# Staging of the layer-1 attention pieces from the packed layout to the matmul operand rows, through a DRAM scratch

A Trainium2 kernel in raw Bass, reviewed for correctness before it was run.

## The reference

~~~python
import numpy as np
import jax
import jax.numpy as jnp
def _softmax(x, axis=-1):
    return jax.nn.softmax(x, axis=axis)
def _gelu(x):
    return jax.nn.gelu(x, approximate=True)
def _silu(x):
    return jax.nn.silu(x)
def _sigmoid(x):
    return jax.nn.sigmoid(x)
def _layernorm(x, axis=-1, eps=1e-05):
    m = jnp.mean(x, axis=axis, keepdims=True)
    v = jnp.var(x, axis=axis, keepdims=True)
    return (x - m) / jnp.sqrt(v + eps)
def _scatter_add(tgt, idx, src, axis=0):
    return tgt.at[idx].add(src)
def _segment_sum(src, seg, n):
    return jax.ops.segment_sum(src, seg, n)
kernel_name = 'mk_gnn_resnorm_d4_gnn_r64_1de653'
def setup_inputs(seed: int=0):
    np.random.seed(seed)
    _w = jnp.asarray
    def _rec_inputs():
        import jax
        import jax.numpy as jnp
        _gk = jax.random.key(seed)
        x = -0.0005121 + 1.001 * jax.random.normal(jax.random.fold_in(_gk, 1), (100000, 32), jnp.float32)
        src = jax.random.randint(jax.random.fold_in(_gk, 2), (25000,), 0, 100000, jnp.int32)
        dst = jax.random.randint(jax.random.fold_in(_gk, 3), (25000,), 0, 100000, jnp.int32)
        _o = jnp.argsort(dst, stable=True)
        src = src[_o]
        dst = dst[_o]
        edge_attr_16 = 0.000196303 + 1.00016 * jax.random.normal(jax.random.fold_in(_gk, 12), (25000, 16), jnp.float32)
        edge_attr_32 = -8.16379e-05 + 0.999858 * jax.random.normal(jax.random.fold_in(_gk, 13), (25000, 32), jnp.float32)
        edge_weight = jax.random.uniform(jax.random.fold_in(_gk, 15), (25000,), jnp.float32, 0.0, 1)
        return (x, src, dst, edge_attr_16, edge_attr_32, edge_weight)
    x, src, dst, edge_attr_16, edge_attr_32, edge_weight = _rec_inputs()
    def _L0_gnn_setup():
        import jax, jax.numpy as jnp
        import numpy as np
        N_NODES = 100000
        N_EDGES = 25000
        D_NODE = 32
        D_EDGE = 16
        D_HID = 64
        D_OUT = 32
        key = jax.random.key(seed)
        ks = jax.random.split(key, 7)
        x = jax.random.normal(ks[0], (N_NODES, D_NODE), dtype=jnp.float32)
        edge_index = jax.random.randint(ks[1], (2, N_EDGES), 0, N_NODES, dtype=jnp.int64)
        edge_attr = jax.random.normal(ks[2], (N_EDGES, D_EDGE), dtype=jnp.float32)
        W1 = jax.random.normal(ks[3], (D_NODE + D_EDGE, D_HID), dtype=jnp.float32) * (2.0 / (D_NODE + D_EDGE)) ** 0.5
        b1 = jnp.zeros((D_HID,), dtype=jnp.float32)
        W2 = jax.random.normal(ks[4], (D_HID, D_OUT), dtype=jnp.float32) * (2.0 / D_HID) ** 0.5
        b2 = jnp.zeros((D_OUT,), dtype=jnp.float32)
        return {'x': x, 'edge_index': edge_index, 'edge_attr': edge_attr, 'W1': W1, 'b1': b1, 'W2': W2, 'b2': b2}
    _L0_gnn_all = _L0_gnn_setup()
    _L0_gnn_in = {k: v for k, v in _L0_gnn_all.items() if k in ('W1', 'b1', 'W2', 'b2')}
    del _L0_gnn_all
    def _L1_gnn_setup():
        import jax, jax.numpy as jnp
        import numpy as np
        N_NODES = 50000
        DEG = 16
        N_HEAD = 4
        F_IN = 32
        F_OUT = 32
        key = jax.random.key(seed)
        k_h, k_w, k_fw, k_fb = jax.random.split(key, 4)
        h = jax.random.normal(k_h, (N_NODES, F_IN), dtype=jnp.float32)
        src = jnp.repeat(jnp.arange(N_NODES, dtype=jnp.int64), DEG)
        offs = (jnp.arange(DEG, dtype=jnp.int64) + 1) * 97
        dst = (src.reshape(N_NODES, DEG) + offs[None, :]).reshape(-1) % N_NODES
        edge_index = jnp.stack([src, dst], axis=0)
        gain = 1.414
        bound_w = gain * np.sqrt(6.0 / (F_IN + F_OUT))
        w = jax.random.uniform(k_w, (N_HEAD, F_IN, F_OUT), jnp.float32, -bound_w, bound_w)
        bound_fc = np.sqrt(1.0 / (2 * F_OUT))
        fc_w = jax.random.uniform(k_fw, (1, 2 * F_OUT), jnp.float32, -bound_fc, bound_fc)
        fc_b = jax.random.uniform(k_fb, (1,), jnp.float32, -bound_fc, bound_fc)
        bias = jnp.zeros((F_OUT,), jnp.float32)
        return {'h': h, 'edge_index': edge_index, 'w': w, 'fc_w': fc_w, 'fc_b': fc_b, 'bias': bias}
    _L1_gnn_all = _L1_gnn_setup()
    _L1_gnn_in = {k: v for k, v in _L1_gnn_all.items() if k in ('w', 'fc_w', 'fc_b', 'bias')}
    del _L1_gnn_all
    def _L2_gnn_setup():
        import jax, jax.numpy as jnp
        import numpy as np
        N_NODES = 100000
        N_EDGES = 25000
        F_IN = 32
        F_OUT = 32
        key = jax.random.key(seed)
        kx, kr, kc, kv, kw = jax.random.split(key, 5)
        x = jax.random.normal(kx, (N_NODES, F_IN), dtype=jnp.float32)
        rows = jnp.sort(jax.random.randint(kr, (N_EDGES,), 0, N_NODES, dtype=jnp.int64))
        cols = jax.random.randint(kc, (N_EDGES,), 0, N_NODES, dtype=jnp.int64)
        vals = jax.random.uniform(kv, (N_EDGES,), dtype=jnp.float32)
        weight = jax.random.normal(kw, (F_IN, F_OUT), dtype=jnp.float32) / np.sqrt(F_IN)
        return {'x': x, 'rows': rows, 'cols': cols, 'vals': vals, 'weight': weight}
    _L2_gnn_all = _L2_gnn_setup()
    _L2_gnn_in = {k: v for k, v in _L2_gnn_all.items() if k in ('weight',)}
    del _L2_gnn_all
    def _L3_gnn_setup():
        import jax, jax.numpy as jnp
        import numpy as np
        N_NODES = 100000
        N_EDGES = 50000
        D = 32
        N_LAYERS = 5
        def _gine_layer(x, edge_attr, src, dst, eps_l, W1_l, b1_l, W2_l, b2_l, n_nodes):
            msg = jax.nn.relu(x[src] + edge_attr)
            agg = jax.ops.segment_sum(msg, dst, num_segments=n_nodes)
            h = (1.0 + eps_l) * x + agg
            h = jax.nn.relu(h @ W1_l.T + b1_l)
            return h @ W2_l.T + b2_l
        key = jax.random.key(seed)
        ks = jax.random.split(key, 8)
        x = jax.random.normal(ks[0], (N_NODES, D), dtype=jnp.float32)
        edge_attr = jax.random.normal(ks[1], (N_EDGES, D), dtype=jnp.float32)
        edge_index = jax.random.randint(ks[2], (2, N_EDGES), 0, N_NODES, dtype=jnp.int64)
        eps = jnp.zeros((N_LAYERS,), dtype=jnp.float32)
        scale = 1.0 / np.sqrt(D)
        W1 = jax.random.normal(ks[3], (N_LAYERS, D, D), dtype=jnp.float32) * scale
        b1 = jax.random.normal(ks[4], (N_LAYERS, D), dtype=jnp.float32) * scale
        W2 = jax.random.normal(ks[5], (N_LAYERS, D, D), dtype=jnp.float32) * scale
        b2 = jax.random.normal(ks[6], (N_LAYERS, D), dtype=jnp.float32) * scale
        return {'x': x, 'edge_attr': edge_attr, 'eps': eps, 'W1': W1, 'b1': b1, 'W2': W2, 'b2': b2, 'edge_index': edge_index}
    _L3_gnn_all = _L3_gnn_setup()
    _L3_gnn_in = {k: v for k, v in _L3_gnn_all.items() if k in ('eps', 'W1', 'b1', 'W2', 'b2')}
    del _L3_gnn_all
    return {'x': x, 'src': src, 'dst': dst, 'edge_attr_16': edge_attr_16, 'edge_attr_32': edge_attr_32, 'edge_weight': edge_weight, 'L0_gnn_W1': _L0_gnn_in['W1'], 'L0_gnn_b1': _L0_gnn_in['b1'], 'L0_gnn_W2': _L0_gnn_in['W2'], 'L0_gnn_b2': _L0_gnn_in['b2'], 'L1_gnn_w': _L1_gnn_in['w'], 'L1_gnn_fc_w': _L1_gnn_in['fc_w'], 'L1_gnn_fc_b': _L1_gnn_in['fc_b'], 'L1_gnn_bias': _L1_gnn_in['bias'], 'L2_gnn_weight': _L2_gnn_in['weight'], 'L3_gnn_eps': _L3_gnn_in['eps'], 'L3_gnn_W1': _L3_gnn_in['W1'], 'L3_gnn_b1': _L3_gnn_in['b1'], 'L3_gnn_W2': _L3_gnn_in['W2'], 'L3_gnn_b2': _L3_gnn_in['b2']}
def reference(x, src, dst, edge_attr_16, edge_attr_32, edge_weight, L0_gnn_W1, L0_gnn_b1, L0_gnn_W2, L0_gnn_b2, L1_gnn_w, L1_gnn_fc_w, L1_gnn_fc_b, L1_gnn_bias, L2_gnn_weight, L3_gnn_eps, L3_gnn_W1, L3_gnn_b1, L3_gnn_W2, L3_gnn_b2):
    import jax
    import jax.numpy as jnp
    def _L0_gnn_ref(x, edge_index, edge_attr, W1, b1, W2, b2):
        import jax, jax.numpy as jnp
        import numpy as np
        N_NODES = 100000
        N_EDGES = 25000
        D_NODE = 32
        D_EDGE = 16
        D_HID = 64
        D_OUT = 32
        row, col = (edge_index[0], edge_index[1])
        inp = jnp.concatenate([x[col], edge_attr], axis=1)
        h = jax.nn.relu(inp @ W1 + b1)
        messages = h @ W2 + b2
        message = jax.ops.segment_sum(messages, row, num_segments=x.shape[0])
        return message
    def _L1_gnn_ref(h, edge_index, w, fc_w, fc_b, bias):
        import jax, jax.numpy as jnp
        import numpy as np
        N_NODES = 50000
        DEG = 16
        N_HEAD = 4
        F_IN = 32
        F_OUT = 32
        n_head, f_in, f_out = w.shape
        n = h.shape[0]
        src, dst = (edge_index[0], edge_index[1])
        hp = jnp.einsum('nf,hfo->hno', h, w)
        w_src = fc_w[0, :f_out]
        w_dst = fc_w[0, f_out:]
        a_src = jnp.einsum('hnf,f->hn', hp, w_src)
        a_dst = jnp.einsum('hnf,f->hn', hp, w_dst)
        e = a_src[:, src] + a_dst[:, dst] + fc_b[0]
        e = jax.nn.leaky_relu(e, negative_slope=0.2)
        seg_max = jax.ops.segment_max(e.T, src, num_segments=n)
        e = jnp.exp(e - seg_max.T[:, src])
        seg_sum = jax.ops.segment_sum(e.T, src, num_segments=n)
        att = e / seg_sum.T[:, src]
        msg = att[:, :, None] * hp[:, dst, :]
        agg = jax.vmap(lambda m: jax.ops.segment_sum(m, src, num_segments=n))(msg)
        out = agg.mean(axis=0) + bias
        return out
    def _L2_gnn_ref(x, rows, cols, vals, weight):
        import jax, jax.numpy as jnp
        import numpy as np
        N_NODES = 100000
        N_EDGES = 25000
        F_IN = 32
        F_OUT = 32
        gathered = x[cols] * vals[:, None]
        z = jax.ops.segment_sum(gathered, rows, num_segments=x.shape[0])
        return z @ weight
    def _L3_gnn_ref(x, edge_attr, eps, W1, b1, W2, b2, edge_index):
        import jax, jax.numpy as jnp
        import numpy as np
        N_NODES = 100000
        N_EDGES = 50000
        D = 32
        N_LAYERS = 5
        def _gine_layer(x, edge_attr, src, dst, eps_l, W1_l, b1_l, W2_l, b2_l, n_nodes):
            msg = jax.nn.relu(x[src] + edge_attr)
            agg = jax.ops.segment_sum(msg, dst, num_segments=n_nodes)
            h = (1.0 + eps_l) * x + agg
            h = jax.nn.relu(h @ W1_l.T + b1_l)
            return h @ W2_l.T + b2_l
        src = edge_index[0]
        dst = edge_index[1]
        n_nodes = x.shape[0]
        out = x
        for l in range(N_LAYERS):
            out = jax.nn.relu(_gine_layer(x, edge_attr, src, dst, eps[l], W1[l], b1[l], W2[l], b2[l], n_nodes))
        return out
    edge_index = jnp.stack([src, dst])
    x = _layernorm(x + _L0_gnn_ref(x, edge_index, edge_attr_16, L0_gnn_W1, L0_gnn_b1, L0_gnn_W2, L0_gnn_b2), axis=-1)
    x = _layernorm(x + _L1_gnn_ref(x, edge_index, L1_gnn_w, L1_gnn_fc_w, L1_gnn_fc_b, L1_gnn_bias), axis=-1)
    x = _layernorm(x + _L2_gnn_ref(x, src, dst, edge_weight, L2_gnn_weight), axis=-1)
    x = _layernorm(x + _L3_gnn_ref(x, edge_attr_32, L3_gnn_eps, L3_gnn_W1, L3_gnn_b1, L3_gnn_W2, L3_gnn_b2, edge_index), axis=-1)
    return x
_drawn_inputs = setup_inputs
def setup_inputs(seed=0):
    import zlib
    import numpy as np
    out = dict(_drawn_inputs(seed))
    spreads = {'L0_gnn_b1': (0.0, 0.342),
     'L0_gnn_b2': (0.0, 0.271),
     'L1_gnn_bias': (0.0, 0.1),
     'L3_gnn_eps': (0.0, 0.8)}
    factors = {'L1_gnn_fc_w': 3.234}
    for name, (base, spread) in spreads.items():
        noise = np.random.default_rng([zlib.crc32(name.encode()), seed]).standard_normal(out[name].shape)
        drawn = base * np.exp(spread * noise) if base else spread * noise
        out[name] = jnp.asarray(drawn.astype(out[name].dtype))
    for name, factor in factors.items():
        out[name] = (out[name] * factor).astype(out[name].dtype)
    return out
~~~

## The kernel before

This version passed the check below.

Parts that the change does not touch are left out, as marked.

~~~python
from contextlib import ExitStack
import concourse.bass as bass
from concourse import mybir
F32 = mybir.dt.float32
I32 = mybir.dt.int32
U8 = mybir.dt.uint8
I8 = mybir.dt.int8
BF16 = mybir.dt.bfloat16
ALU = mybir.AluOpType
ACT = mybir.ActivationFunctionType
AXX = mybir.AxisListType.X
P = 128
NODES, EDGES, F = 100000, 25000, 32
C = P // F
NT = -(-EDGES // (C * P))
J = NT * P
ROWS = C * J
KB = 7
NB = NT // KB
W = KB * P
SUB = 8
SW = J // SUB
HEADS = 4
PARTS = 3
HALF = 32768
SC = HALF // P
EP, ER = 125, 200
ATT = 16 + 32 + 1 + 1
ROW4 = 2 * F
NEG = -1.0e30
EPS = 1e-5
SPLIT, PAD, FAR = 51000.0, 110000.0, 30000.0
HID = 64
GINE = 1
NL = 3 + GINE
DJ = NODES // C
DW = 512
DR = DW // P
ND = -(-DJ // DW)
EARLY = 5
DL = 3
BG = 7
NW = 9 * C + 5
N_CONST = 12
assert SUB * HEADS == F and SW * SUB == J and NT % KB == 0 and ROWS % (P * BG) == 0
STEPS = {
    "turn_in": (1, 1, 0, 0, 0), "ln_rows": (2, 3, 1, 1, 0), "rows_out": (1, 1, 0, 0, 1), "ln": (2, 3, 1, 0, 0),
# ... lines 48 to 50 left out
D_PE, D_ACT, D_DVE, D_STEPS = 4, 12, 9, 10
def dense_order():
    order = []
    for k in range(D_STEPS * (-(-ND // DL)) + 6):
        for lane in range(DL):
            u, n = divmod(k - 3 * lane, D_STEPS)
            if u >= 0 and DL * u + lane < ND:
                order.append((DL * u + lane, n))
    return order
FILL = (0, 35, 7)
class Count:
    def __init__(self, pe=0, act=0, dve=0, load=0, store=0):
        self.pe, self.act, self.dve, self.load, self.store = pe, act, dve, load, store
def count_steps():
    before, now = {}, [(0,) * 5, (0,) * 5]
    def step(lane, kind, *key):
        assert key not in before
        before[key] = Count(*now[lane])
        now[lane] = tuple(a + b for a, b in zip(now[lane], STEPS[kind]))
    for b in range(NB):
        step(b % 2, "turn_in", "turn", 1, b)
    for L in range(3):
        if L == 1:
            step(0, "score", "score", 0)
        for b in range(SUB if L == 1 else NB):
            step(b % 2, ("edge", "attend", "scale")[L], "msg", L, b)
        before["sums", L] = Count(*now[1])
        for b in range(NB):
            step(b % 2, "rows_out", "table", L, b)
        if L == 0:
            for b in range(NB):
                step(b % 2, "turn_in", "turn", 0, b)
        before["back", L] = Count(*now[1])
        for b in range(NB):
            step(b % 2, "ln", "local", L, b)
        for b in range(NB):
            step(b % 2, "ln_rows", "other", L, b)
            if L == 2:
                step(b % 2, "to_row4", "to4", b)
                step(b % 2, "mlp", "last", 0, b)
                step(b % 2, "final", "final", 0, b)
    for b in range(NB):
        step(b % 2, "from_row4", "from4", b)
    before["sums", 3] = before["back", 3] = Count(*now[1])
    for b in range(NB):
        step(b % 2, "mlp", "last", 1, b)
        step(b % 2, "final", "final", 1, b)
    return before, now
def build(nc, x, src, dst, ea16, ea32, ew, w1a, b1a, w2a, b2a, watt, fcw, fcb, batt, wz, wzt, eps, wg, bg, out):
    ctx = ExitStack()
    with ctx:
        def sb(name, shape, dt=F32):
            return ctx.enter_context(nc.sbuf_tensor(name, shape, dt))
        def sem(name):
            return ctx.enter_context(nc.semaphore(name))
        def dram(name, shape, dt=F32):
            return nc.dram_tensor(name, shape, dt, kind="Internal").ap()
        attN = dram("attN", (EDGES, ATT))
        attS = dram("attS", (ROWS, ATT))
        row4 = dram("row4", (ROWS, ROW4))
        table = dram("table", (ROWS, F))
        upd = dram("upd", (ROWS, F))
        sorted_d = [dram(f"sorted{i}", (HALF + 2, 1)) for i in range(2)]
        list_d = dram("list", (HALF, 1))
        mask_d = [dram(f"mask{i}", (2, ROWS), U8) for i in range(2)]
        big = sb("big", [P, 4 * J])
        S, D, T1, T2 = (big[:, i * J:(i + 1) * J] for i in range(4))
        rest = sb("rest", [P, J])
        EA = rest[:, :]
        at = [0]
        def part(n):
            a = rest[:, at[0]:at[0] + n]
            at[0] += n
            assert at[0] <= J
            return a
        flips = part(16 * 2 * SC // 4).bitcast(I8).rearrange("p (k w) -> p k w", k=16)
        va, vb, t0, t1, t2, t3 = (part(2 * SC) for _ in range(6))
        srt = [part(SC), part(SC)]
        iop = part(SC)
        nat32, nat16, nat_w = big[0:EP, 0:6400], big[0:EP, 6400:9600], big[0:EP, 9600:9800]
        nat_dst, nat_src = (big[0:EP, a:a + 200].bitcast(I32) for a in (9800, 10000))
        index2, gray = (big[:, a:a + 2 * SC].bitcast(I32) for a in (10240, 10752))
        nat_att = big[0:EP, 2 * J:2 * J + ER * ATT]
        NS, NE, PF, QB = (sb(n, [P, J], U8) for n in ("not_start", "not_end", "first_seg", "last_seg"))
        RI = [sb(f"rows{i}", [P, W]) for i in range(2)]
        AB = [sb(f"arg{i}", [P, W]) for i in range(2)]
        HB = [sb(f"hid{i}", [P, W]) for i in range(2)]
        X3 = [sb(f"res{i}", [P, W]) for i in range(2)]
        RA = sb("edge_rows", [P, KB * C * ATT])
        mask8 = RA[:, 0:98].bitcast(U8).rearrange("p (m f) -> p m f", m=2)
        G = [RA[:, i * BG * F:(i + 1) * BG * F] for i in range(4)]
        ident = sb("ident", [P, P])
        center = sb("center", [P, P])
        mean = sb("mean", [P, P])
        shf = sb("shf", [P, P])
        shb = sb("shb", [P, P])
        ltri = part(P)
        wA = sb("wA", [P, 2, P])
        wE = sb("wE", [64, 2, P])
        wB = sb("wB", [P, 2, P])
        wH = sb("wH", [P, 4, P])
        wSc = rest[:, 0:2 * SUB * P].rearrange("p (s q m) -> p s q m", s=2, q=SUB)
        wSel = rest[0:PARTS * C * HEADS, 2 * SUB * P:2 * SUB * P + HEADS * P // 2].bitcast(BF16).rearrange("p (h m) -> p h m", h=HEADS)
        marks = rest[0:PARTS * C * HEADS, 3 * SUB * P:3 * SUB * P + C * HEADS]
        proj = sb("proj", [P, 2 * HEADS])
        e32, hm, hmt = sb("piece_marks", [P, F]), sb("head_marks", [P, HEADS]), sb("head_rows", [HEADS, P])
        ends, run = sb("ends", [P, 2 * F]), sb("running", [HEADS, 3 * F + 1])
        wZ = sb("wZ", [P, 2, P])
        wG = sb("wG", [P, 2 * GINE, P])
        wX = sb("wX", [P, GINE, P])
        cols = sb("cols", [P, 32])
        zero_c, eps_c, cb_c, fcb_c, b1a_c, b2a_c, batt_c = (cols[:, i:i + 1] for i in range(7))
        carry, ctmp, spare, eps2_c = (cols[:, i:i + 1] for i in range(7, 11))
        bg_c = cols[:, 11:11 + 2 * GINE]
        eps_g = cols[:, 21:21 + GINE]
        rs_c = cols[:, 26:28]
        cy_c = cols[:, 28:30]
        rm_c = cols[:, 30:32]
        fcr = sb("fcr", [P, 2 * F])
        cb_row = sb("cb_row", [P, F])
        wat = sb("wat", [P, 4 * F])
        wtmp = part(4 * F)
        packed = X3[0][:, 0:SW].bitcast(U8).rearrange("p (m w) -> p m w", m=4)
        ns8, ne8, pf8, qb8 = (packed[:, m, :] for m in range(4))
        sc_, mx_, tm_, sm_ = (T1[:, m * SW:(m + 1) * SW] for m in range(4))
        cut = T1[:, SW:SW + PARTS * SW // 2].bitcast(BF16).rearrange("p (a w) -> p a w", a=PARTS)
        parts = T1[0:PARTS * C * HEADS, 4 * SW:4 * SW + SUB * SW // 2].bitcast(BF16).rearrange("p (k w) -> p k w", k=SUB)
        rowb = X3[0][0:1, 0:2 * P + 1]
        sG, dG, jI = (sb(n, [P, C * NT], I32) for n in ("src_id", "dst_id", "src_row"))
        sU = sb("src_end", [P, C * NT], I32)
        dUI = sb("dst_end", [P, C * NT], I32)
        home, frm = sb("home", [P, C * NT], I32), sb("from", [P, C * NT], I32)
        pos1, eid = sb("position", [P, C * NT], I32), sb("edge_id", [P, C * NT], I32)
        eI = frm
        ps = [[ctx.enter_context(nc.psum_tensor(f"ps{l}{u}", [P, 1024], F32)) for u in range(2)] for l in range(2)]
        pi = ps[1][1]
        pc = ps[1][1][:, W:W + P]
        dR, dA, dH, dX = ([S[:, (4 * l + i) * DW:(4 * l + i + 1) * DW] for l in range(DL)] for i in range(4))
        dP = [[(ps[0][0], ps[0][1], ps[1][0])[l][:, u * DW:(u + 1) * DW] for u in range(2)] for l in range(DL)]
        inv = sb("inverse", [P, max(DL * 4 * DR, 2 * KB * C)])
        consts = sem("consts")
        w_zero = sem("weights_cleared")
        w_in = sem("weights_in")
        src_in = sem("src_in")
        nat_in = sem("natural_in")
        nat_rows = sem("natural_rows")
        attn_out = sem("attn_out")
        ready = sem("weights_ready")
        wz_mm = sem("wz_mm")
        turn_rdy, turned = sem("turn_ready"), sem("turned")
        small_rdy, small_mm = sem("small_ready"), sem("small_mm")
        dchain = sem("dve_chain")
        srt_rdy = sem("sorted_ready")
        srt_out = sem("sorted_out")
        nb_in = sem("neighbours_in")
        pieces_in = sem("pieces_in")
        mask_rdy, mask_out, mask_in = sem("mask_ready"), sem("mask_out"), sem("mask_in")
        idx_rdy = sem("index_ready")
        pool_ok = sem("pool_chain")
        ga = [sem("att_rows0"), sem("att_rows1")]
        dcol = sem("dst_col")
        atts_out = [sem("atts_out0"), sem("atts_out1")]
        gx = [sem("x_src_rows"), sem("x_dst_rows")]
        pe_n = [sem("pe_lane0"), sem("pe_lane1")]
        act_n = [sem("act_lane0"), sem("act_lane1")]
        dve_n = [sem("dve_lane0"), sem("dve_lane1")]
        ld_n = [sem("load_lane0"), sem("load_lane1")]
        st_n = [sem("store_lane0"), sem("store_lane1")]
        ra_in = sem("edge_rows_in")
        dpe, dact, ddve, dld, dst_ = ([sem(f"dense_{n}{l}") for l in range(DL)] for n in ("pe", "act", "dve", "load", "store"))
        e_rdy, e_exp = sem("exp_ready"), sem("exp_done")
        att_rdy, parts_in = sem("att_ready"), sem("att_parts_in")
        fix_n = sem("prefix_ready")
        tot_n = sem("total_ready")
        cr_rdy, cr_mm, cr_used = sem("carry_ready"), sem("carry_shifted"), sem("carry_used")
        gs = [sem(f"picked_in{i}") for i in range(C * NT // BG)]
        ss = [sem(f"put_out{i}") for i in range(C * NT // BG)]
        upd_n = sem("updates_out")
        zeroed = sem("zeroed")
        r4_out = [sem("row4_out0"), sem("row4_out1")]
        table_out = sem("table_out")
        g4 = [sem("row4_in0"), sem("row4_in1")]
        fin = sem("final_put")
        block = ctx.enter_context(nc.Block())
        def blk(t, b, w=W):
            return t[:, b * w:(b + 1) * w]
        def rows128(t, b):
            return t.rearrange("(b k p c) w -> b p k (c w)", b=NB, k=KB, p=P, c=C)[b]
        def xrows(t, i):
            j0 = min(i * DW, DJ - DW)
            return t.rearrange("(j c) f -> j (c f)", c=C)[j0:j0 + DW, :].rearrange("(p r) q -> p (r q)", r=DR)
        NA = KB * C * ATT
        att_buf = [T1[:, i * NA:(i + 1) * NA] for i in range(2)]
        N4 = KB * C * ROW4
        r4_buf = [T1[:, i * N4:(i + 1) * N4] for i in range(2)]
        g4_buf = [T2[:, i * N4:(i + 1) * N4] for i in range(2)]
        before, _ = count_steps()
        order = dense_order()
        def kview(t):
            return t.rearrange("p (k w) -> p k w", k=KB)
        def dense_blocks(l):
            return -(-(ND - l) // DL)
        def uses(b):
            return b // 2
        @block.sync
        def _(sp):
            sp.dma_start(nat_src, src.rearrange("(p r) -> p r", r=ER)).then_inc(src_in, 16)
            sp.dma_start(nat_dst, dst.rearrange("(p r) -> p r", r=ER)).then_inc(nat_in, 16)
            sp.dma_start(nat_w, ew.rearrange("(p r) -> p r", r=ER)).then_inc(nat_in, 16)
            sp.dma_start(nat16, ea16.rearrange("(p r) w -> p (r w)", r=ER)).then_inc(nat_in, 16)
            sp.dma_start(nat32, ea32.rearrange("(p r) w -> p (r w)", r=ER)).then_inc(nat_in, 16)
            sp.wait_ge(consts, N_CONST)
            sp.wait_ge(w_zero, 1)
            n = 0
            def win(o, i):
                nonlocal n
                sp.dma_start(o, i).then_inc(w_in, 16)
                n += 1
            def column(v):
                return v.rearrange("(f o) -> f o", o=1)
            with nc.allow_non_contiguous_dma(reason="small weights"):
                for c in range(C):
                    q = slice(F * c, F * c + F)
                    g, h = divmod(c, 2)
                    win(wA[q, g, HID * h:HID * h + HID], w1a[0:F, :])
                    win(wE[16 * c:16 * c + 16, g, HID * h:HID * h + HID], w1a[F:F + 16, :])
                    win(wB[HID * h:HID * h + HID, g, q], w2a)
                    win(wat[q, :], watt.rearrange("f h o -> f (h o)"))
                    win(wZ[q, 0, q], wzt)
                    win(wG[q, :, q], wg[:, 8:10, :])
                    win(bg_c[q, :], bg[:, 8:10])
                    win(b2a_c[q, :], column(b2a))
                    win(batt_c[q, :], column(batt))
# ... lines 284 to 304 left out
                    sp.dma_start(o[0:98, 0:256].rearrange("q (g p) -> q g p", g=2),
                                 base[off:off + ROWS].rearrange("(g q p) -> q g p", g=2, q=98)).then_inc(nb_in, 16)
                for off, o in ((0, t2[:, 0:196]), (1, t2[:, 256:452]), (2, t3[:, 0:196])):
                    sp.dma_start(o, base[off:off + ROWS].rearrange("(p f) -> p f", p=P)).then_inc(nb_in, 16)
            def masks_out(i):
                sp.wait_ge(mask_rdy, i + 1)
                with nc.allow_non_contiguous_dma(reason="rows of 196 bytes"):
                    sp.dma_start(mask_d[i].rearrange("m (p f) -> p m f", p=P), mask8).then_inc(mask_out, 16)
                sp.wait_ge(mask_out, 16 * (i + 1))
            def masks_in(i):
                for m, o in ((0, NS), (1, NE)):
                    for c in range(C):
                        sp.dma_start(o[F * c:F * c + F, :],
                                     mask_d[i][m:m + 1, c * J:(c + 1) * J].to_broadcast([F, J])).then_inc(mask_in, 16)
            def after_list(i, k):
                sp.wait_ge(srt_rdy, k)
                sp.dma_start(list_d.rearrange("(p f) o -> p (f o)", p=P), t0[:, 0:256]).then_inc(srt_out, 16)
                sp.wait_ge(srt_out, 16 * k)
                sp.dma_start(t1[0:98, 0:256].rearrange("q (g p) -> q g p", g=2),
                             list_d.rearrange("n o -> (n o)")[0:ROWS].rearrange("(g q p) -> q g p", g=2, q=98)).then_inc(nb_in, 16)
            after_sort(0, 1)
            masks_out(0)
            masks_in(0)
            for b in range(NB):
                sp.wait_ge(ga[b % 2], 16 * C * KB * (uses(b) + 1))
                sp.dma_start(rows128(attS, b), kview(att_buf[b % 2])).then_inc(atts_out[b % 2], 16)
            after_sort(1, 2)
            masks_out(1)
            after_list(0, 3)
            for i in range(2):
                sp.wait_ge(atts_out[i], 16 * uses(NB + 1 - i))
            def lane_done(l, n):
                if n.pe:
                    sp.wait_ge(pe_n[l], n.pe)
                if n.act:
                    sp.wait_ge(act_n[l], n.act)
                if n.store:
                    sp.wait_ge(st_n[l], 16 * n.store)
            def load(l, n, ap):
                lane_done(l, n)
                sp.dma_start(kview(RI[l][:, :]) if len(ap.shape) == 3 else RI[l][:, :], ap).then_inc(ld_n[l], 16)
            def store(l, n, ap):
                sp.wait_ge(act_n[l], n.act + 1)
                sp.dma_start(ap, kview(RI[l][:, :]) if len(ap.shape) == 3 else RI[l][:, :]).then_inc(st_n[l], 16)
            def edge_rows(b, free):
                free(b)
                sp.dma_start(kview(RA[:, :]), rows128(attS, b)).then_inc(ra_in, 16)
            def read4(b):
                if b:
                    sp.wait_ge(dve_n[(b - 1) % 2], before["to4", b - 1].dve + 1)
                else:
                    sp.wait_ge(pe_n[1], before["other", 2, 1].pe)
            for L in range(3):
                def read_before(b):
                    if b:
                        sp.wait_ge(act_n[(b - 1) % 2], before["msg", L, b - 1].act + 1)
                if L in (0, 2):
                    for b in range(NB):
                        edge_rows(b, read_before)
                else:
                    sp.wait_ge(att_rdy, 1)
                    for a in range(PARTS):
                        for c in range(C):
                            row = (a * C + c) * HEADS
                            for k in range(SUB):
                                q = F * c + HEADS * k
                                sp.dma_start(parts[row:row + HEADS, k, :], cut[q:q + HEADS, a, :]).then_inc(parts_in, 16)
                for b in range(NB):
                    store(b % 2, before["table", L, b], rows128(table, b))
                for b in range(2):
                    sp.wait_ge(st_n[b], 16 * (before["table", L, NB - 2 + (NB - b) % 2].store + 1))
                sp.sem_inc(table_out, 1)
                if L == 0:
                    for m, o in ((0, ns8), (1, ne8)):
                        sp.dma_start(o, mask_d[0][m].rearrange("(k o w) -> k o w", o=1, w=SW).to_broadcast([F, HEADS, SW])).then_inc(pieces_in, 16)
                sp.wait_ge(upd_n, L + 1)
                for b in range(NB):
                    if L == 2:
                        edge_rows(b, read4)
                    if L < 2 or b < 2:
                        load(b % 2, before["other", L, b], rows128(upd, b))
                    if L == 2:
                        sp.wait_ge(act_n[b % 2], before["to4", b].act + 2)
                        sp.dma_start(rows128(row4, b), kview(r4_buf[b % 2])).then_inc(r4_out[b % 2], 16)
                        if b + 2 < NB:
                            sp.wait_ge(pe_n[b % 2], before["other", L, b].pe + 1)
                            sp.dma_start(kview(RI[b % 2][:, :]), rows128(upd, b + 2)).then_inc(ld_n[b % 2], 16)
            masks_in(1)
            sp.wait_ge(fin, 16 * 2 * C * NT)
        @block.gpsimd
        def _(pool):
            done = [0]
            def const(i):
                done[0] += 1
                i.then_inc(consts, 1)
                pool.wait_ge(consts, done[0])
            def bands(t, c, value):
                q = slice(F * c, F * c + F)
                const(nc.gpsimd.memset(t[q, q], value))
            for i, (t, value) in enumerate(((ident, 0.0), (ltri, 1.0), (mean, 0.0))):
                nc.gpsimd.memset(t[:, :], value).then_inc(pool_ok, 1)
                pool.wait_ge(pool_ok, i + 1)
            const(nc.gpsimd.affine_select(out=ident[:, :], in_=ident[:, :], compare_op=ALU.not_equal, fill=1.0,
                                          base=0, pattern=[[-1, P]], channel_multiplier=1))
            const(nc.gpsimd.affine_select(out=ltri[:, :], in_=ltri[:, :], compare_op=ALU.is_gt, fill=0.0,
                                          base=0, pattern=[[1, P]], channel_multiplier=-1))
            for c in range(C):
                bands(mean, c, 1.0 / F)
            const(nc.gpsimd.iota(index2[:, 0:SC], pattern=[[1, SC]], base=0, channel_multiplier=SC))
            const(nc.gpsimd.iota(index2[:, SC:2 * SC], pattern=[[1, SC]], base=HALF, channel_multiplier=SC))
            const(nc.gpsimd.iota(pos1[:, :], pattern=[[P, C * NT]], base=1, channel_multiplier=1))
            const(nc.gpsimd.iota(eid[:, :], pattern=[[1, C * NT]], base=0, channel_multiplier=ER))
            const(nc.gpsimd.iota(frm[:, 0:4], pattern=[[1, 4]], base=ER - 4, channel_multiplier=ER))
            const(nc.gpsimd.memset(cols[:, :], 0.0))
            assert done[0] == N_CONST
            def gather(o, t, index, m, signal):
                nc.gpsimd.indirect_dma_start(
                    out=o, out_offset=None, in_=t, in_offset=bass.IndirectOffsetOnAxis(ap=index[:, m:m + 1], axis=0),
                    bounds_check=t.shape[0] - 1, oob_is_err=False).then_inc(signal, 16)
            def scatter(t, index, m, i, signal):
                nc.gpsimd.indirect_dma_start(
                    out=t, out_offset=bass.IndirectOffsetOnAxis(ap=index[:, m:m + 1], axis=0), in_=i, in_offset=None,
                    bounds_check=t.shape[0] - 1, oob_is_err=False).then_inc(signal, 16)
            def tiles(b):
                return [(k * C + c, c * NT + b * KB + k) for k in range(KB) for c in range(C)]
            pool.wait_ge(attn_out, 16)
            pool.wait_ge(idx_rdy, 1)
            for b in range(NB):
# ... lines 433 to 489 left out
        def _(act):
# ... lines 491 to 603 left out
            for L in range(3):
                if L == 1:
                    wait_pe(0, before["score", 0].pe + 1)
                    one(nc.scalar.activation(sc_, ps[0][0][:, 0:SW], ACT.Identity, bias=fcb_c), 0)
                    act.wait_ge(e_rdy, 1)
                    nc.scalar.activation(sc_, sc_, ACT.Exp).then_inc(e_exp, 1)
# ... lines 610 to 653 left out
        def _(pe):
# ... lines 655 to 797 left out
            dense_some(len(order))
            pe.wait_ge(idx_rdy, 3)
            pe.wait_ge(ready, 3)
            for l in range(DL):
                pe.wait_ge(dact[l], D_ACT * dense_blocks(l))
                pe.wait_ge(ddve[l], D_DVE * dense_blocks(l))
            def turn_in(s, rows):
                pe.wait_ge(gx[s], 16 * C * NT)
                for b in range(NB):
                    begin(b % 2, before["turn", s, b])
                    turn_tiles(b % 2, 0, lambda k: rows[:, b * W + k * P:b * W + (k + 1) * P])
            turn_in(1, D)
            shifts = [0]
            def carries(w):
                for i in range(C - 1):
                    if shifts[0]:
                        pe.wait_ge(cr_used, shifts[0])
                    shifts[0] += 1
                    pe.wait_ge(cr_rdy, shifts[0])
                    nc.tensor.matmul(pc[:, 0:1], w[:, :], ctmp, start=True, stop=True).then_inc(cr_mm, 1)
                pe.wait_ge(cr_used, shifts[0])
            def carries_packed(back):
                for turn in range(2):
                    if shifts[0]:
                        pe.wait_ge(cr_used, shifts[0])
                    shifts[0] += 1
                    pe.wait_ge(cr_rdy, shifts[0])
                    if turn == 0:
                        r = nc.tensor.matmul(pc[0:HEADS, 0:2 * F], hm[:, :], ends[:, :], start=True, stop=True)
                    else:
                        r = nc.tensor.matmul(pc[:, 2 * F:3 * F], hmt[:, :], run[:, 2 * F + back:3 * F + back], start=True, stop=True)
                    r.then_inc(cr_mm, 1)
                pe.wait_ge(cr_used, shifts[0])
            for L in range(3):
                fb, bb = (T2, T1) if L == 1 else (T1, T2)
                if L == 1:
                    pe.wait_ge(ready, 4)
                    begin(0, before["score", 0])
                    begin(1, before["msg", 1, 1])
                    for q in range(SUB):
                        for side, t in enumerate((S, D)):
                            r = mm(ps[0][0], wSc[:, side, q, :], blk(t, q, SW), start=q + side == 0, stop=q + side == SUB)
                    r.then_inc(pe_n[0], 1)
                    for back in range(4):
                        carries_packed(back % 2)
                for b in range(SUB if L == 1 else NB):
                    l, n = b % 2, before["msg", L, b]
                    if L == 0:
                        begin(l, n)
                        pe.wait_ge(act_n[l], n.act + 1)
                        turn_tiles(l, 0, lambda k: HB[l][:, k * 64:(k + 1) * 64], 64)
                        for g in range(2):
                            o = ps[l][1 - g]
                            pe.wait_ge(act_n[l], n.act + 2)
                            mm(o, wA[:, g, :], blk(D, b), stop=False)
                            mm(o, wE[:, g, :], AB[l][0:64, :], start=False).then_inc(pe_n[l], 1)
                        pe.wait_ge(act_n[l], n.act + 4)
                        mm(ps[l][1], wB[:, 0, :], HB[l][:, :], stop=False)
                        mm(ps[l][1], wB[:, 1, :], X3[l][:, :], start=False).then_inc(pe_n[l], 1)
                    elif L == 1:
                        begin(l, n)
                        pe.wait_ge(parts_in, 16 * PARTS * C * SUB)
                        for h in range(4):
                            if h:
                                pe.wait_ge(dve_n[l], n.dve + h)
                            mm(ps[l][0], wSel[:, h, :], parts[:, b, :]).then_inc(pe_n[l], 1)
                            pe.wait_ge(dve_n[l], n.dve + h + 1)
                            mm(ps[l][1], wH[:, h, :], HB[l][:, 0:SW], start=(h == 0), stop=(h == 3)).then_inc(pe_n[l], 1)
                    elif L == 2:
                        begin(l, n)
                        pe.wait_ge(act_n[l], n.act + 1)
                        turn_tiles(l, 0, lambda k: HB[l][:, k * P:(k + 1) * P])
                wa = wZ[:, 1, :] if L == 2 else center[:, :]
                begin(1, before["sums", L])
                carries(shf)
                for b in range(NB):
                    pe.wait_ge(fix_n, L * NB + b + 1)
                    pe_rows_out(b % 2, before["table", L, b], blk(fb, b), wa)
                if L == 0:
                    turn_in(0, T2)
                begin(1, before["back", L])
                carries(shb)
                for b in range(NB):
                    pe.wait_ge(tot_n, L * NB + b + 1)
                    pe_ln(b % 2, before["local", L, b], blk(S, b), blk(bb, b), wa)
                for b in range(NB):
                    pe_ln_rows(b % 2, before["other", L, b], blk(D, b))
                    if L == 2:
                        l = b % 2
                        begin(l, before["to4", b])
                        for u, t in enumerate((S, D)):
                            turn_tiles(l, u, lambda k: t[:, b * W + k * P:b * W + (k + 1) * P])
                        pe_mlp(l, before["last", 0, b], 0, blk(S, b))
                        pe_final(l, before["final", 0, b], blk(S, b), AB[l])
            for b in range(NB):
                l, n = b % 2, before["from4", b]
                begin(l, n)
                pe.wait_ge(act_n[l], n.act + 2)
                for v, rows in enumerate((HB[l], X3[l])):
                    turn_tiles(l, v, lambda k: rows[:, k * P:(k + 1) * P])
            begin(1, before["sums", 3])
            carries(shf)
            carries(shb)
            for b in range(NB):
                l = b % 2
                pe.wait_ge(tot_n, 3 * NB + b + 1)
                pe_mlp(l, before["last", 1, b], 0, blk(D, b), blk(T2, b))
                pe_final(l, before["final", 1, b], blk(D, b), AB[l])
        @block.vector
        def _(dve):
            v = nc.vector
            chain = [0]
            def link(i):
                chain[0] += 1
                i.then_inc(dchain, 1)
                dve.wait_ge(dchain, chain[0])
            for t in (wA, wE, wB, wH, wZ, wG):
                v.memset(t[:, :, :], 0.0)
            link(v.memset(RI[0][:, :], 0.0))
            dve.sem_inc(w_zero, 1)
            dve.wait_ge(consts, N_CONST)
            link(v.tensor_scalar(gray, index2, 1, None, ALU.logical_shift_right))
            link(v.tensor_tensor(gray, gray, index2, ALU.bitwise_xor))
# ... lines 921 to 1097 left out
            for s in range(2):
                link(v.tensor_tensor(wtmp[:, :].rearrange("p (h o) -> p h o", h=4), wat[:, :].rearrange("p (h o) -> p h o", h=4),
                                     fcr[:, s * F:(s + 1) * F].rearrange("p (h o) -> p h o", h=1).to_broadcast([P, 4, F]), ALU.mult))
                link(v.tensor_reduce(proj[:, s * HEADS:(s + 1) * HEADS], wtmp[:, :].rearrange("p (h o) -> p h o", h=4), AXX, ALU.add))
            link(v.tensor_scalar(eps_g, eps_g, 1.0, None, ALU.add))
            for g in range(GINE):
# ... lines 1104 to 1215 left out
            dense_some(len(order))
            link(v.tensor_reduce(marks, ident[0:PARTS * C * HEADS, 0:PARTS * C * HEADS].rearrange("p (a m) -> p m a", a=PARTS), AXX, ALU.add))
            v.tensor_copy(wSel.rearrange("p h (c f) -> p c h f", f=F),
                          marks.rearrange("p (c h o) -> p c h o", c=C, o=1).to_broadcast([PARTS * C * HEADS, C, HEADS, F]))
            link(v.memset(wSc[:, :, :, :], 0.0))
            for side in range(2):
                for c in range(C):
                    q = slice(F * c, F * c + F)
                    for k in range(SUB):
                        a = F * c + HEADS * k
                        v.tensor_copy(wSc[q, side, k, a:a + HEADS], proj[q, side * HEADS:(side + 1) * HEADS])
            v.tensor_reduce(e32[:, :], ident[:, :].rearrange("p (k h) -> p k h", h=HEADS), AXX, ALU.add)
            v.tensor_reduce(hm[:, :], ident[:, :].rearrange("p (k h) -> p h k", h=HEADS), AXX, ALU.add)
            link(v.tensor_copy(hmt[:, :].rearrange("p (k h) -> p k h", h=HEADS),
                               ident[0:HEADS, 0:HEADS].rearrange("p (o h) -> p o h", o=1).to_broadcast([HEADS, F, HEADS])))
            dve.sem_inc(ready, 1)
            def one(i, l):
# ... lines 1233 to 1264 left out
            def packed_scan(o, i, mask, prod, largest, back):
                d = slice(None, None, -1) if back else slice(None)
                at = slice(0, 1) if back else slice(SW - 1, SW)
                none = NEG if largest else 0.0
                ops = (ALU.add, ALU.max) if largest else (ALU.mult, ALU.add)
# ... lines 1270 to 1278 left out
                dve.wait_ge(cr_mm, shifts[0])
                link(v.tensor_copy(run[:, 0:2 * F], pc[0:HEADS, 0:2 * F]))
                dve.sem_inc(cr_used, 1)
                if largest:
# ... lines 1283 to 1326 left out
            for L in range(4):
                fb, bb = (T2, T1) if L == 1 else (T1, T2)
                if L == 1:
                    dve.wait_ge(pieces_in, 16 * 2)
                    link(v.tensor_scalar(ctmp, e32[:, F - 1:F], -1.0, 1.0, ALU.mult, ALU.add))
                    link(v.tensor_tensor(ne8[:, SW - 1:SW], ne8[:, SW - 1:SW], ctmp, ALU.mult))
                    v.tensor_tensor_scan(pf8, ns8, ns8, 1.0, ALU.mult, ALU.min)
                    link(v.tensor_tensor_scan(qb8[:, ::-1], ne8[:, ::-1], ne8[:, ::-1], 1.0, ALU.mult, ALU.min))
# ... lines 1335 to 1344 left out
                    link(v.tensor_tensor(sc_, sc_, sm_, ALU.mult))
                    link(v.tensor_copy(cut[:, 0, :], sc_))
                    link(v.tensor_tensor(sc_, sc_, cut[:, 0, :], ALU.subtract))
                    link(v.tensor_copy(cut[:, 1, :], sc_))
                    v.tensor_tensor(cut[:, 2, :], sc_, cut[:, 1, :], ALU.subtract).then_inc(att_rdy, 1)
                for b in range(SUB if L == 1 else NB):
                    l, n = b % 2, before["msg", L, b] if L < 3 else None
                    if L == 0:
# ... lines 1353 to 1355 left out
                    elif L == 1:
                        for h in range(4):
                            dve.wait_ge(pe_n[l], n.pe + 2 * h + 1)
                            one(v.tensor_tensor(HB[l][:, 0:SW], blk(D, b, SW), ps[l][0][:, 0:SW], ALU.mult), l)
                        dve.wait_ge(pe_n[l], n.pe + 8)
                        one(v.tensor_copy(blk(T2, b, SW), ps[l][1][:, 0:SW]), l)
                        dve.wait_ge(dve_n[l], n.dve + 5)
                    elif L == 2:
# ... lines 1364 to 1366 left out
                    else:
                        dve.wait_ge(act_n[l], before["from4", b].act + 3)
                    scan_block(fb, fb, NS, b, False, SW if L == 1 else W)
                carries(fb[:, J - 1:J], PF[:, J - 1:J], False)
                for b in range(NB):
# ... lines 1372 to 1396 left out
def kernel(**inputs):
# ... lines 1398 to 1413 left out
    for name, v in laid:
        v = _np.ascontiguousarray(v)
        arrays[f"in_{name}"] = v
        args.append(nc.dram_tensor(f"in_{name}", v.shape, _mybir.dt.from_np(v.dtype), kind="ExternalInput").ap())
    args.append(nc.dram_tensor("out_0", (NODES, F), F32, kind="ExternalOutput").ap())
# ... lines 1419 to 1422 left out
~~~

## The change

The attention weights of layer 1 sit in `cut` as three bfloat16 pieces on all 128 partitions. The selection matmul wants them as 48 rows of `parts`, eight blocks per row. The earlier version moved them with 96 small SBUF-to-SBUF copies. This version writes `cut` once to a DRAM scratch `att_d`, waits for it, and reads it back with 12 larger transfers whose DRAM-side view does the regrouping, so the sync queue issues 13 DMAs instead of 96.

~~~diff
--- before.py
+++ after.py
@@ -109,8 +109,9 @@
         attS = dram("attS", (ROWS, ATT))
         row4 = dram("row4", (ROWS, ROW4))
         table = dram("table", (ROWS, F))
         upd = dram("upd", (ROWS, F))
+        att_d = dram("att_parts", (P, PARTS, SW), BF16)
         sorted_d = [dram(f"sorted{i}", (HALF + 2, 1)) for i in range(2)]
         list_d = dram("list", (HALF, 1))
         mask_d = [dram(f"mask{i}", (2, ROWS), U8) for i in range(2)]
         big = sb("big", [P, 4 * J])
@@ -218,9 +219,9 @@
         st_n = [sem("store_lane0"), sem("store_lane1")]
         ra_in = sem("edge_rows_in")
         dpe, dact, ddve, dld, dst_ = ([sem(f"dense_{n}{l}") for l in range(DL)] for n in ("pe", "act", "dve", "load", "store"))
         e_rdy, e_exp = sem("exp_ready"), sem("exp_done")
-        att_rdy, parts_in = sem("att_ready"), sem("att_parts_in")
+        att_rdy, parts_out, parts_in = sem("att_ready"), sem("att_parts_out"), sem("att_parts_in")
         fix_n = sem("prefix_ready")
         tot_n = sem("total_ready")
         cr_rdy, cr_mm, cr_used = sem("carry_ready"), sem("carry_shifted"), sem("carry_used")
         gs = [sem(f"picked_in{i}") for i in range(C * NT // BG)]
@@ -362,14 +363,15 @@
                     for b in range(NB):
                         edge_rows(b, read_before)
                 else:
                     sp.wait_ge(att_rdy, 1)
+                    sp.dma_start(att_d, cut).then_inc(parts_out, 16)
+                    sp.wait_ge(parts_out, 16)
                     for a in range(PARTS):
                         for c in range(C):
                             row = (a * C + c) * HEADS
-                            for k in range(SUB):
-                                q = F * c + HEADS * k
-                                sp.dma_start(parts[row:row + HEADS, k, :], cut[q:q + HEADS, a, :]).then_inc(parts_in, 16)
+                            sp.dma_start(parts[row:row + HEADS, :, :],
+                                         att_d[F * c:F * c + F, a, :].rearrange("(k h) w -> h k w", h=HEADS)).then_inc(parts_in, 16)
                 for b in range(NB):
                     store(b % 2, before["table", L, b], rows128(table, b))
                 for b in range(2):
                     sp.wait_ge(st_n[b], 16 * (before["table", L, NB - 2 + (NB - b) % 2].store + 1))
@@ -855,9 +857,9 @@
                         mm(ps[l][1], wB[:, 0, :], HB[l][:, :], stop=False)
                         mm(ps[l][1], wB[:, 1, :], X3[l][:, :], start=False).then_inc(pe_n[l], 1)
                     elif L == 1:
                         begin(l, n)
-                        pe.wait_ge(parts_in, 16 * PARTS * C * SUB)
+                        pe.wait_ge(parts_in, 16 * PARTS * C)
                         for h in range(4):
                             if h:
                                 pe.wait_ge(dve_n[l], n.dve + h)
                             mm(ps[l][0], wSel[:, h, :], parts[:, b, :]).then_inc(pe_n[l], 1)
~~~

## The check

The check is the build for the chip, then a run in the instruction-level simulator with its race detector on. The run must end, and the outputs must be finite and agree with the reference within bounds. The ways it can end:

A. it passes
B. a data race: two accesses to the same memory (SBUF, PSUM or DRAM) that nothing orders, a PSUM bank conflict among them
C. a semaphore race: a wait that different increments can meet, or an increment or clear that is not ordered with a wait and can change what the wait sees
D. deadlock or hang: instructions wait on each other for ever, whether the build finds the cycle, the simulator stops, or the run times out
E. NaN or inf turns up in an output or on the way
F. wrong values: finite, but they differ from the reference by more than the check allows
G. a read of memory that was never written or still holds another tile's data, or an access out of bounds
H. the build refuses the kernel: no space, an operand or instruction that the hardware rules do not allow, or a check of the builder such as low-precision accumulation
I. the chip stops the program with an error

## The review, before the run

The sizes are C = 4, NT = 49, J = 6272, SUB = 8, SW = 784, HEADS = 4, PARTS = 3, F = 32.

**DRAM round trip (most at risk).** `att_d` is written by `sp.dma_start(att_d, cut).then_inc(parts_out, 16)` and read by the 12 loads after it. The DMA page of the Trainium skill says that sharing a queue does not order a read behind an earlier write, and that only the full completion count does. `sp.wait_ge(parts_out, 16)` stands between the two. The branch runs only for L == 1, so `parts_out` reaches 16 once and needs no per-trip count. Nothing else names `att_d`.

**Index map.** The old copy put `cut[F*c + HEADS*k + h, a, :]` into `parts[row + h, k, :]`. The new source `att_d[F*c:F*c+F, a, :]` is [32, 784]. With `"(k h) w -> h k w", h=HEADS` it becomes [4, 8, 784], whose element (h, k, w) is row F*c + 4k + h. This is the same map. For c = 3, a = 2 the destination rows are 44 to 47 of 48. The last source partition is 96 + 28 + 3 = 127.

**Shapes and dtypes.** `cut` is 1176 fp32 words bitcast to [128, 3, 784] BF16, which is the shape and dtype of `att_d`, so no cast is needed on the sync queue. The destination [4, 8, 784] equals the source shape. The last dimension is a contiguous run of 1568 bytes on both sides. The partition stays in dim 0 of the SBUF operand, and the regrouping is done on the DRAM side, as it should be.

**Counts.** The loads make 3 × 4 = 12 increments of 16, so `parts_in` ends at 192. The wait is `pe.wait_ge(parts_in, 16 * PARTS * C)` = 192. It asks for the whole sum, so a mix of partial completions cannot satisfy it. No other visible wait uses `parts_in`. A wait on the old 1536 in an omitted section would hang, but none appears among the visible uses.

**Uninitialised reads.** `cut[:, 0, :]`, `cut[:, 1, :]` and `cut[:, 2, :]` are all written over 128 partitions before `att_rdy`. The first two are linked on `dchain`, and the third carries the `att_rdy` increment. All of `att_d` is therefore defined, and the 12 loads cover all 48 × 8 × 784 elements of `parts`.

**Reuse of T1.** `cut` occupies columns 784 to 1959 of T1 and `parts` columns 3136 to 6271, so they are disjoint. In layer 1 `bb` is T1, so the backward work overwrites both later. The read of `cut` completes before `wait_ge(parts_out, 16)` releases SP. SP then issues the loads, PE waits for all of them, PE increments `pe_n`, and DVE waits on `pe_n` in every attend trip. The chain is one link longer than before and unbroken. Between `att_rdy` and those waits the visible DVE writes go to `HB` and T2, not to T1.

**Deadlock.** The new wait depends only on a DMA already issued on SP, which itself needs only `att_rdy`. SP reaches it in the same place as before. The table stores follow it as they did.

**Resources.** One more semaphore makes about 130 declared, against the 256 on the core, of which some are reserved. The new names `att_parts` and `att_parts_out` are unused elsewhere in the visible code. The DRAM scratch is about 0.6 MB. The largest load has 32 short runs, far from any descriptor limit.

**Numerics.** The bytes moved are the same, so the three-way bfloat16 split and the sums over `wSel` are unchanged. PSUM use is not touched.

The place that deserves the least trust is the `att_d` write and read-back with its two counts. Each was closed by a quoted wait.

Chances: A 94%, B 1.5%, C 0.5%, D 1%, E 0.3%, F 1%, G 0.5%, H 1%, I 0.2%.

Forecast: A

## The result

The version passed the check.

## An earlier try

An earlier version of this change was refused by the build:

~~~text
AssertionError: Cannot rearrange SBTensorHandle or PSumTensorHandle across different partitions
  line 1418, in kernel: build(nc, *args)
  line 255, in build: @block.sync
  line 370, in _: cut[F * c:F * c + F, a, :].rearrange("(k h) w -> h k w", h=HEADS)).then_inc(parts_in, 16)
~~~

From that version to this one:

~~~diff
--- before.py
+++ after.py
@@ -104,18 +104,19 @@
         def sem(name):
             return ctx.enter_context(nc.semaphore(name))
         def dram(name, shape, dt=F32):
             return nc.dram_tensor(name, shape, dt, kind="Internal").ap()
         attN = dram("attN", (EDGES, ATT))
         attS = dram("attS", (ROWS, ATT))
         row4 = dram("row4", (ROWS, ROW4))
         table = dram("table", (ROWS, F))
         upd = dram("upd", (ROWS, F))
+        att_d = dram("att_parts", (P, PARTS, SW), BF16)
         sorted_d = [dram(f"sorted{i}", (HALF + 2, 1)) for i in range(2)]
         list_d = dram("list", (HALF, 1))
         mask_d = [dram(f"mask{i}", (2, ROWS), U8) for i in range(2)]
         big = sb("big", [P, 4 * J])
         S, D, T1, T2 = (big[:, i * J:(i + 1) * J] for i in range(4))
         rest = sb("rest", [P, J])
         EA = rest[:, :]
         at = [0]
         def part(n):
@@ -213,19 +214,19 @@
         gx = [sem("x_src_rows"), sem("x_dst_rows")]
         pe_n = [sem("pe_lane0"), sem("pe_lane1")]
         act_n = [sem("act_lane0"), sem("act_lane1")]
         dve_n = [sem("dve_lane0"), sem("dve_lane1")]
         ld_n = [sem("load_lane0"), sem("load_lane1")]
         st_n = [sem("store_lane0"), sem("store_lane1")]
         ra_in = sem("edge_rows_in")
         dpe, dact, ddve, dld, dst_ = ([sem(f"dense_{n}{l}") for l in range(DL)] for n in ("pe", "act", "dve", "load", "store"))
         e_rdy, e_exp = sem("exp_ready"), sem("exp_done")
-        att_rdy, parts_in = sem("att_ready"), sem("att_parts_in")
+        att_rdy, parts_out, parts_in = sem("att_ready"), sem("att_parts_out"), sem("att_parts_in")
         fix_n = sem("prefix_ready")
         tot_n = sem("total_ready")
         cr_rdy, cr_mm, cr_used = sem("carry_ready"), sem("carry_shifted"), sem("carry_used")
         gs = [sem(f"picked_in{i}") for i in range(C * NT // BG)]
         ss = [sem(f"put_out{i}") for i in range(C * NT // BG)]
         upd_n = sem("updates_out")
         zeroed = sem("zeroed")
         r4_out = [sem("row4_out0"), sem("row4_out1")]
         table_out = sem("table_out")
@@ -357,23 +358,25 @@
             for L in range(3):
                 def read_before(b):
                     if b:
                         sp.wait_ge(act_n[(b - 1) % 2], before["msg", L, b - 1].act + 1)
                 if L in (0, 2):
                     for b in range(NB):
                         edge_rows(b, read_before)
                 else:
                     sp.wait_ge(att_rdy, 1)
+                    sp.dma_start(att_d, cut).then_inc(parts_out, 16)
+                    sp.wait_ge(parts_out, 16)
                     for a in range(PARTS):
                         for c in range(C):
                             row = (a * C + c) * HEADS
                             sp.dma_start(parts[row:row + HEADS, :, :],
-                                         cut[F * c:F * c + F, a, :].rearrange("(k h) w -> h k w", h=HEADS)).then_inc(parts_in, 16)
+                                         att_d[F * c:F * c + F, a, :].rearrange("(k h) w -> h k w", h=HEADS)).then_inc(parts_in, 16)
                 for b in range(NB):
                     store(b % 2, before["table", L, b], rows128(table, b))
                 for b in range(2):
                     sp.wait_ge(st_n[b], 16 * (before["table", L, NB - 2 + (NB - b) % 2].store + 1))
                 sp.sem_inc(table_out, 1)
                 if L == 0:
                     for m, o in ((0, ns8), (1, ne8)):
                         sp.dma_start(o, mask_d[0][m].rearrange("(k o w) -> k o w", o=1, w=SW).to_broadcast([F, HEADS, SW])).then_inc(pieces_in, 16)
                 sp.wait_ge(upd_n, L + 1)
~~~

## Which parts matter

Each of these was run through the same check:

- the change without its part at lines 366 to 366 (from `for a in range(PARTS):`) of the kernel before: produced NaN or inf ("NonfiniteError: att_parts has 25088 nan elements, 100%")
- the change without its part at lines 369 to 371 (from `for k in range(SUB):`) of the kernel before: failed with a semaphore race ("SemaphoreRace: PE (I-12859) waits for semaphore $160 att_parts_in >= 192, which can be met by SP (I-228) (incremented it to 16), SP (I-229) (incremented it to 32), SP (I-230) (incremented it to 48), SP (I-231) (incremented it to 64), SP (I-232) (incremented it to 80), SP (I-233) (incremented it to 96), SP (I-234) (incremented it to 112), SP (I-235) (incremented it to 128), SP (I-236) (incremented it to 144), SP (I-237) (incremented it to 160), SP (I-238) (incremented it to 176), SP (I-239) (incremented it to 192) and also by SP (I-230) (incremented it to")

## Why

The change moves the regrouping of the attention pieces from 96 small copies to one store and 12 loads. It rests on five points.

**The DRAM view.** The load's source, `att_d[F * c:F * c + F, a, :].rearrange("(k h) w -> h k w", h=HEADS)`, splits 32 rows into 8 × 4 and puts the 4 first. The earlier try applied the same `rearrange` to `cut`, which is in SBUF, and the build refused it: "Cannot rearrange SBTensorHandle or PSumTensorHandle across different partitions". On `att_d` the rows are ordinary DRAM addresses, so the view builds. The SBUF side, `parts[row:row + HEADS, :, :]`, keeps its partitions in dim 0.

**The map.** Element (h, k, w) of the view is row F·c + 4k + h, piece a. The old loop read row `q = F * c + HEADS * k` plus h into `parts[row + h, k, :]`, so both maps agree. A swapped `"(h k) w -> h k w"` would have the right shape and build the wrong rows; that was not run.

**The store.** `sp.dma_start(att_d, cut).then_inc(parts_out, 16)` is the only writer of `att_d`. The run without that store and its wait gave "att_parts has 25088 nan elements, 100%". 25088 is 32 × 784, the source of exactly one load, so the read found a DRAM scratch that nothing had filled.

With the store in place, `sp.wait_ge(parts_out, 16)` orders the loads behind it. The semaphore receives one increment of 16 in the whole kernel, because the branch runs only when L is 1. The store itself follows `sp.wait_ge(att_rdy, 1)`, and `att_rdy` is raised by the write of `cut[:, 2, :]`, after the linked writes of the other two pieces.

**The count.** PARTS × C is 12, each load adds 16, and `pe.wait_ge(parts_in, 16 * PARTS * C)` asks for 192, the whole sum. The run that kept the inner loop over SUB had 96 copies, which add up to 1536, against the same wait for 192. It failed with a semaphore race: twelve SP increments, I-228 to I-239, can meet the wait, "and also by" a second sequence, of which the printed message shows only the start, I-230. With only 12 loads there is just one set of increments that reaches 192.

The opposite slip, 12 loads against the old wait for 1536, would leave PE waiting on a value never reached; that was not run.

**T1.** `cut` takes columns 784 to 1959 and `parts` columns 3136 to 6271, so the store and the loads do not overlap. The later overwrite of T1 comes after DVE's waits on `pe_n` in the attend trips, for counts that PE reaches only after its wait on `parts_in`.

The evidence leaves two things open. No run removed `sp.wait_ge(parts_out, 16)` alone, so its need is argued from the code and the Trainium skill's page on DMA, not from a run. No timing is shown, so whether 13 transfers beat 96 is unsettled.

## On a chip

The simulator's pass leaves open the timing of the DRAM round trip, which nothing shown measures. For correctness, the Trainium skill's page "DMA: Bandwidth & Descriptors" says that only the full completion count means all data has landed. The code waits for exactly that on both `parts_out` and `parts_in`.

## The review in hindsight

The forecast was right. Two steps decided it: working out element (h, k, w) as row F*c + 4k + h, and matching "12 increments of 16" against the wait for 192. The second is the point that the run with the inner loop kept in place shows to be fatal when it is off.

The review also noted that the regrouping is "done on the DRAM side, as it should be", which is the point on which the earlier try was refused. It put the least trust in the store, the read-back and their two counts, and both runs with a part left out failed in that area. It left one possibility conditional, a wait on the old 1536 in an omitted section; the pass closes that.

## What to carry to other kernels

When many small transfers are merged into a few, recompute the total that the consumer waits for: a wait below the total can be met by different increments, as the run with 96 copies against 192 showed. When a layout change moves partitions into a later dimension, do the regrouping on a DRAM view or with separate copies, as the version before did; the builder refused a `rearrange` across partitions on the SBUF operand. A DRAM scratch needs its store, and the read-back must be ordered behind the store's completion, as here by a wait for its full completion count, because a shared queue does not order a read behind a write.
